# A change to a kernel

A Trainium2 kernel in raw Bass. Each change is traced through the code before it is run; then its result is given, and at the end why.

## The inputs

From the reference program:

~~~python
kernel_name = 'mk_vit_tower_d2_tok_img768_r4_787efd'
~~~

The reference program's inputs, by name, type and shape:

~~~text
x: float32 [64, 64, 64, 3]
L0_tok_W: float32 [768, 192]
L0_tok_b: float32 [192]
L0_tok_pos_emb: float32 [16, 192]
L0_attn_W_qkv: float32 [192, 576]
L0_attn_b_qkv: float32 [576]
L0_ffn_phi: float32 [4, 256, 192]
L0_ffn_w1: float32 [4, 192, 768]
L0_ffn_b1: float32 [4, 768]
L0_ffn_w2: float32 [4, 768, 192]
L0_ffn_b2: float32 [4, 192]
L1_attn_qA: float32 [192, 48]
L1_attn_qB: float32 [48, 192]
L1_attn_kA: float32 [192, 48]
L1_attn_kB: float32 [48, 192]
L1_attn_vA: float32 [192, 48]
L1_attn_vB: float32 [48, 192]
L1_attn_o_w: float32 [192, 192]
L1_ffn_Wg: float32 [192, 4]
L1_ffn_bg: float32 [4]
L1_ffn_Wge: float32 [4, 192, 8]
L1_ffn_bge: float32 [4, 8]
L1_ffn_W1: float32 [32, 192, 768]
L1_ffn_b1: float32 [32, 768]
L1_ffn_W2: float32 [32, 768, 192]
L1_ffn_b2: float32 [32, 192]
~~~

## The kernel

This version passes the check below. Parts that the changes do not touch are left out, as marked.

~~~python
import numpy as np
import concourse.bass as bass
from concourse import mybir
from contextlib import ExitStack
F32 = mybir.dt.float32
BF16 = mybir.dt.bfloat16
U32 = mybir.dt.uint32
I32 = mybir.dt.int32
ACT = mybir.ActivationFunctionType
ALU = mybir.AluOpType
AX = mybir.AxisListType
P = 128
IMAGES, PATCHES, D = 64, 16, 192
TOKENS = IMAGES * PATCHES
TILES = TOKENS // P
TILE_IMAGES = P // PATCHES
KD, NKD = 96, 2
PATCH_CHUNKS = 768 // P
EPS = 1e-5
BIG = float(2.0 ** 100)
SLOT_E, SLOTS, HID = 4, 256, 768
ALL_SLOTS = SLOT_E * SLOTS
SLOT_CHUNKS = ALL_SLOTS // P
HC = HID // P
HALF = HID // 2
# ... lines 26 to 33 left out
TOPK = 4
MOE_TILES = (TOPK * TOKENS + EXPERTS * (P - 1)) // P
LANE_BITS = 7
KQ = 64
ROW = D + KQ + TOPK
TOPK_SHIFT = TOKENS.bit_length() - 1
class Chain:
    def __init__(self, eng, sem, base=0, turn=None):
        self.eng, self.sem, self.base, self.n, self.turn = eng, sem, base, 0, turn
    def after(self, ins):
        self.n += 1
        ins.then_inc(self.sem, 1)
        self.eng.wait_ge(self.sem, self.base + self.n)
        if self.turn is not None:
            self.eng.sem_inc(self.turn, 1)
class Scope(ExitStack):
    ended = []
    def __init__(self, nc, stage):
        super().__init__()
        self.nc, self.stage = nc, stage
    def sb(self, name, shape, dt=F32):
        return self.enter_context(self.nc.sbuf_tensor(f"{self.stage}_{name}", shape, dt))
    def ps(self, name, shape, dt=F32):
        return self.enter_context(self.nc.psum_tensor(f"{self.stage}_{name}", shape, dt))
    def sem(self, name):
        sem = self.nc.alloc_semaphore(f"{self.stage}_{name}")
        Scope.ended.append(sem)
        return sem
    @staticmethod
    def retire(nc):
        nc.clear_and_free_semaphores(Scope.ended)
        nc.all_engine_barrier()
        Scope.ended = []
    def block(self):
        return self.enter_context(self.nc.Block())
# ... lines 69 to 77 stand in the diff
        acc = [s.ps(f"acc{i}", [P, 512]) for i in range(TILES)]
        w_in = [s.sem(f"w_in{j}") for j in range(PATCH_CHUNKS)]
        rows_in, bias_ready, acc_ready, h_done = (s.sem(n) for n in ("rows_in", "bias_ready", "acc_ready", "h_done"))
        block = s.block()
        @block.sync
        def _(sp):
# ... lines 84 to 89 stand in the diff
        @block.scalar
        def _(act):
            act.dma_start(g.ident[:], g.d_ident).then_inc(g.ident_in, 16)
            act.dma_start(pos[:], pos_rows).then_inc(rows_in, 16)
            act.dma_start(tokb[:], tok_b_rows).then_inc(rows_in, 16)
        @block.tensor
        def _(pe):
            pe.wait_ge(g.ident_in, 16)
            keep_busy(pe, g, acc[-1], 6)
            for j in range(PATCH_CHUNKS):
                pe.wait_ge(w_in[j], 32)
                for i in range(TILES):
                    mm = pe.matmul(acc[i][:, 0:D], x_sb[:, j, i * P:(i + 1) * P], w_sb[:, j, :],
                                   start=(j == 0), stop=(j == PATCH_CHUNKS - 1))
                    if j == PATCH_CHUNKS - 1:
                        mm.then_inc(acc_ready, 1)
        @block.vector
        def _(dve):
            dve.wait_ge(rows_in, 32)
            dve.tensor_tensor(pos[:], pos[:], tokb[:], ALU.add).then_inc(bias_ready, 1)
            dve.wait_ge(bias_ready, 1)
            for i in range(TILES):
                dve.wait_ge(acc_ready, i + 1)
                dve.tensor_tensor(g.h[:, i, :], acc[i][:, 0:D], pos[:], ALU.add).then_inc(h_done, 1)
            dve.wait_ge(h_done, TILES)
def layernorm(nc, g, stage, banks=None, loads=(), loaded=None):
    with Scope(nc, stage) as s:
# ... lines 117 to 120 left out
        stats_ready, mv_ready, step, var_ready, sd_ready, xn_ready, t_ready, xnT_done = (
            s.sem(n) for n in ("stats_ready", "mv_ready", "step", "var_ready", "sd_ready", "xn_ready", "t_ready", "xnT_done"))
        block = s.block()
        @block.sync
        def _(sp):
            for dst, src in loads:
                sp.dma_start(dst, src).then_inc(loaded, 16)
        @block.vector
        def _(dve):
# ... lines 130 to 136 left out
            dve.tensor_scalar(ve[:], mv[:, :, 1], EPS, None, ALU.add).then_inc(var_ready, 1)
# ... lines 138 to 144 left out
            for i in range(TILES):
                dve.tensor_scalar(g.xn[:, i, :], g.h[:, i, :], r[:, i:i + 1], nmr[:, i:i + 1],
                                  ALU.mult, ALU.add).then_inc(xn_ready, 1)
        @block.tensor
        def _(pe):
            pe.wait_ge(g.ident_in, 16)
            keep_busy(pe, g, psT[-1], 16)
            for i in range(TILES):
                pe.wait_ge(xn_ready, i + 1)
                for k in range(NKD):
                    at = (i % 2 * NKD + k) * P
# ... lines 156 to 158 left out
        def _(act):
            act.wait_ge(var_ready, 1)
            act.activation(sd[:], ve[:], ACT.Sqrt).then_inc(sd_ready, 1)
            for j in range(TILES // 2):
                act.wait_ge(t_ready, 2 * j + 2)
                for k in range(NKD):
                    src = psT[j][0:KD, :].rearrange("p (i k c) -> p i k c", i=2, k=NKD)[:, :, k, :]
                    dst = g.xnT[:, k, 2 * j * P:(2 * j + 2) * P].rearrange("p (i c) -> p i c", i=2)
                    act.activation(dst, src, ACT.Copy).then_inc(xnT_done, 1)
HEADS_U = 6
KEYS_DEEP = 3
class Attend:
    def __init__(self, s, g, units, scale, rows, heads_per_group):
        self.s, self.g, self.units, self.scale = s, g, units, scale
        self.qT = s.sb("qT", [rows, 2, TOKENS])
        self.kT = s.sb("kT", [KD, 2, TOKENS])
        self.kTm = s.sb("kTm", [rows, KEYS_DEEP, HEADS_U, P])
        self.hm = s.sb("hm", [KD, heads_per_group])
        self.v = s.sb("v", [P, TILES, D])
        self.nmax, self.rsum, self.rinv = (s.sb(n, [P, 2, HEADS_U]) for n in ("nmax", "rsum", "rinv"))
        self.prob = s.sb("prob", [P, 2, HEADS_U, P])
        self.probT = s.sb("probT", [P, 2, HEADS_U, P])
        self.sc = [s.ps(f"sc{i}", [P, 2, 512]) for i in range(2)]
        self.pt = [s.ps(f"pt{i}", [P, 512]) for i in range(2)]
        self.av = [s.ps(f"av{i}", [P, 512]) for i in range(2)]
        (self.km_pool, self.km_dve, self.sc_ready, self.max_raw, self.max_ready, self.exp_done, self.rinv_ready,
         self.pt_ready, self.ptc_act, self.ptc_dve, self.av_ready, self.av_done) = (
            s.sem(n) for n in ("km_pool", "km_dve", "sc_ready", "max_raw", "max_ready", "exp_done", "rinv_ready",
                               "pt_ready", "ptc_act", "ptc_dve", "av_ready", "av_done"))
    def scores(self, pe, u, operands):
        pe.wait_ge(self.km_pool, u + 1)
        pe.wait_ge(self.km_dve, u + 1)
        if u >= 2:
            pe.wait_ge(self.exp_done, HEADS_U * (u - 1))
        for b in range(2):
            q, k = operands(u, b)
            mm = pe.matmul(self.sc[u % 2][:, b, 0:3 * P], q, k, start=True, stop=True)
        mm.then_inc(self.sc_ready, 1)
    def transposes(self, pe, u):
        if u >= 1:
            pe.wait_ge(self.ptc_act, u)
            pe.wait_ge(self.ptc_dve, u)
        for hd in range(HEADS_U):
            tr = pe.transpose(self.pt[hd // 4][:, (hd % 4) * P:(hd % 4 + 1) * P], self.prob[:, u % 2, hd, :], self.g.ident[:])
        tr.then_inc(self.pt_ready, 1)
    def wait_values(self, pe, u):
        pe.wait_ge(self.ptc_act, u + 1)
        pe.wait_ge(self.ptc_dve, u + 1)
        if u >= 2:
            pe.wait_ge(self.av_done, u - 1)
    def exps(self, act, u, heads):
        if heads[0] == 0:
            act.wait_ge(self.max_ready, u + 1)
            if u >= 2:
                act.wait_ge(self.pt_ready, u - 1)
                act.wait_ge(self.rinv_ready, u - 1)
        for hd in heads:
            act.activation(self.prob[:, u % 2, hd, :], self.sc[u % 2][:, hd // 3, (hd % 3) * P:(hd % 3 + 1) * P], ACT.Exp,
                           bias=self.nmax[:, u % 2, hd:hd + 1], scale=self.scale,
                           accum_out=self.rsum[:, u % 2, hd:hd + 1]).then_inc(self.exp_done, 1)
    def leave_act(self, act, u):
        act.wait_ge(self.pt_ready, u + 1)
        if u >= 2:
            act.wait_ge(self.av_ready, u - 1)
        act.activation(self.probT[:, u % 2, 0:4, :], self.pt[0][:].rearrange("p (h c) -> p h c", h=4), ACT.Copy
                       ).then_inc(self.ptc_act, 1)
    def leave_dve(self, dve, u):
        dve.wait_ge(self.pt_ready, u + 1)
        if u >= 2:
            dve.wait_ge(self.av_ready, u - 1)
        dve.tensor_copy(self.probT[:, u % 2, 4:6, :], self.pt[1][:, 0:2 * P].rearrange("p (h c) -> p h c", h=2)
                        ).then_inc(self.ptc_dve, 1)
    def maximum(self, dve, u):
        dve.wait_ge(self.sc_ready, u + 1)
        if u >= 2:
            dve.wait_ge(self.exp_done, HEADS_U * (u - 1))
        b = u % 2
        dve.tensor_reduce(self.nmax[:, b, :].rearrange("p (a h) -> p a h", a=2),
                          self.sc[b][:, :, 0:3 * P].rearrange("p a (h c) -> p a h c", h=3), AX.X, ALU.max, negate=True
                          ).then_inc(self.max_raw, 1)
        dve.wait_ge(self.max_raw, u + 1)
        dve.tensor_scalar(self.nmax[:, b, :], self.nmax[:, b, :], self.scale, None, ALU.mult).then_inc(self.max_ready, 1)
    def inverse(self, dve, u):
# ... lines 242 to 362 stand in the diff
    KM = KD + TILE_IMAGES + PATCHES
    UNITS = TILES
    with Scope(nc, "at1") as s:
        wa, wva = s.sb("wa", [KD, NKD, QK_RANK]), s.sb("wva", [KD, NKD, RANK])
        wb, wvb = s.sb("wb", [QK_RANK, 2, D]), s.sb("wvb", [RANK, D])
        wr = s.sb("wr", [QK_RANK, 2, D])
        ow = s.sb("ow", [KD, NKD, D])
        low, low_v = s.sb("low", [QK_RANK, TOKENS]), s.sb("low_v", [RANK, TOKENS])
        cosT, sinT = (s.sb(n, [KD, 512]) for n in ("cosT", "sinT"))
        rope = s.sb("rope", [KD, 2, 2, 512])
        oT = s.sb("oT", [KD, 2, 2, P])
        t = Attend(s, g, UNITS, 1.0 / float(np.sqrt(DH)), KM, GH)
        w_in, rot_ready, low_ready, low_done, qk_ready, cs_done, rope_done, v_ready, v_done, oT_ready, o_ready, prob_ready, step = (
            s.sem(n) for n in ("w_in", "rot_ready", "low_ready", "low_done", "qk_ready", "cs_done", "rope_done", "v_ready",
                               "v_done", "oT_ready", "o_ready", "prob_ready", "step"))
        banks = [t.sc[0][:, 0], t.sc[0][:, 1], t.sc[1][:, 0], t.sc[1][:, 1], t.pt[0][:], t.pt[1][:], t.av[0][:], t.av[1][:]]
        loads = [(ow[:], a["o_w"]), (t.hm[:], a["head_mask1"]), (cosT[:], a["cosT"]), (sinT[:], a["sinT"])]
        loads += [(wa[:], a["qkA"]), (wb[:], a["qkB"]), (wva[:], a["vA"]), (wvb[:], a["vB"])]
        loads += [(t.qT[KD:KM, b, :], a["mask_q"]) for b in range(2)]
        loads += [(t.kTm[KD:KM, b, :, :], a["mask_k"]) for b in range(KEYS_DEEP)]
        layernorm(nc, g, "ln2", banks[0:4], loads, w_in)
        block = s.block()
        def keys(eng, u, heads, sem):
            if u >= KEYS_DEEP:
                eng.wait_ge(t.sc_ready, u - KEYS_DEEP + 1)
            for j in heads:
                op = eng.tensor_scalar(t.kTm[0:KD, u % KEYS_DEEP].rearrange("p (g h) c -> p g h c", g=2)[:, :, j, :],
                                       t.kT[:, :, u * P:(u + 1) * P], t.hm[:, j:j + 1], None, ALU.mult)
            op.then_inc(sem, 1)
        parts = [(x, grp, half) for x in range(2) for grp in range(2) for half in range(2)]
        @block.tensor
        def _(pe):
            pe.wait_ge(w_in, 16 * len(loads))
            for n in range(4):
                first, half = (wa, wva)[n // 2], n % 2
                for k in range(NKD):
                    mm = pe.matmul(banks[n][0:first.shape[2], :], first[:, k, :], g.xnT[:, k, half * 512:(half + 1) * 512],
                                   start=(k == 0), stop=(k == NKD - 1))
                mm.then_inc(low_ready, 1)
            pe.wait_ge(rot_ready, 4)
            for n, (x, grp, half) in enumerate(parts):
# ... lines 404 to 406 left out
                for r, m in enumerate((wb, wr)):
                    mm = pe.matmul(banks[2 * (n % 4) + r][0:KD, :], m[:, x, grp * KD:(grp + 1) * KD],
                                   low[:, half * 512:(half + 1) * 512], start=True, stop=True)
                mm.then_inc(qk_ready, 1)
            for i in range(TILES):
                pe.wait_ge(cs_done, 2 * (5 + i // 2))
                pe.matmul(banks[i][:, 0:D], low_v[:, i * P:(i + 1) * P], wvb[:], start=True, stop=True).then_inc(v_ready, 1)
            def operands(u, b):
                return t.qT[:, b, u * P:(u + 1) * P], t.kTm[:, u % KEYS_DEEP, 3 * b:3 * b + 3, :]
            def values(u):
                t.wait_values(pe, u)
                for hd in range(HEADS_U):
                    grp, j = hd // GH, hd % GH
                    mm = pe.matmul(t.av[u % 2][j * DH:(j + 1) * DH, grp * P:(grp + 1) * P], t.v[:, u, hd * DH:(hd + 1) * DH],
                                   t.probT[:, u % 2, hd, :], start=True, stop=True)
                mm.then_inc(t.av_ready, 1)
            def project(u):
                pe.wait_ge(oT_ready, u + 1)
                for k in range(NKD):
                    mm = pe.matmul(t.av[u % 2][:, 256:256 + D], oT[:, u % 2, k, :], ow[:, k, :],
                                   start=(k == 0), stop=(k == NKD - 1))
                mm.then_inc(o_ready, 1)
            pe.wait_ge(v_done, TILES)
# ... lines 430 to 444 left out
        def _(act):
            for n in range(4):
                dst, half = (low, low_v)[n // 2], n % 2
                act.wait_ge(low_ready, n + 1)
                act.activation(dst[:, half * 512:(half + 1) * 512], banks[n][0:dst.shape[0], :], ACT.Copy).then_inc(low_done, 1)
            for i in range(TILES):
                act.wait_ge(v_ready, i + 1)
                act.activation(t.v[:, i, :], banks[i][:, 0:D], ACT.Copy).then_inc(v_done, 1)
            def leave_values(u):
                act.wait_ge(t.av_ready, u + 1)
                if u >= 2:
                    act.wait_ge(o_ready, u - 1)
                act.activation(oT[:, u % 2, :, :], t.av[u % 2][0:KD, 0:2 * P].rearrange("p (g c) -> p g c", g=2), ACT.Copy
                               ).then_inc(oT_ready, 1)
# ... lines 459 to 470 left out
        def _(pool):
            pool.wait_ge(rope_done, len(parts))
            pool.wait_ge(w_in, 16 * len(loads))
# ... lines 474 to 476 left out
        def _(dve):
            c = Chain(dve, step)
            dve.wait_ge(w_in, 16 * len(loads))
            for x in range(2):
                src = wb[:, x, :].rearrange("p (h r d) -> p h r d", h=HEADS_U, r=2)
                dst = wr[:, x, :].rearrange("p (h r d) -> p h r d", h=HEADS_U, r=2)
                dve.tensor_scalar(dst[:, :, 0, :], src[:, :, 1, :], -1.0, None, ALU.mult).then_inc(rot_ready, 1)
                dve.tensor_copy(dst[:, :, 1, :], src[:, :, 0, :]).then_inc(rot_ready, 1)
            for n, (x, grp, half) in enumerate(parts):
                dst = (t.qT[0:KD] if x == 0 else t.kT[:])[:, grp, half * 512:(half + 1) * 512]
                dve.wait_ge(qk_ready, n + 1)
                if n >= 2:
                    dve.wait_ge(rope_done, n - 1)
                dve.tensor_tensor(rope[:, n % 2, 0, :], banks[2 * (n % 4)][0:KD, :], cosT[:], ALU.mult).then_inc(cs_done, 1)
                dve.tensor_tensor(rope[:, n % 2, 1, :], banks[2 * (n % 4) + 1][0:KD, :], sinT[:], ALU.mult).then_inc(cs_done, 1)
                dve.wait_ge(cs_done, 2 * n + 2)
                dve.tensor_tensor(dst, rope[:, n % 2, 0, :], rope[:, n % 2, 1, :], ALU.add).then_inc(rope_done, 1)
            def finish(u):
                dve.wait_ge(o_ready, u + 1)
                dve.tensor_tensor(g.h[:, u, :], g.h[:, u, :], t.av[u % 2][:, 256:256 + D], ALU.add).then_inc(t.av_done, 1)
# ... lines 497 to 515 left out
def slot_weights(nc, g, CT, Dn, zn):
    with Scope(nc, "slw") as s:
# ... lines 518 to 526 left out
            s.sem(n) for n in ("step", "cl_ready", "lg_ready", "cmax_ready", "cexp_ready", "rz_ready", "cw_ready", "tp_ready",
                               "ct_done", "dl_ready", "dsub_ready", "dexp_ready", "dsum_ready", "dn_done"))
# ... lines 529 to 538 left out
        def _(pe):
# ... lines 540 to 544 left out
            def logits(i):
                if i >= 2:
                    pe.wait_ge(lg_ready, i - 1)
                for half in range(2):
                    for k in range(NKD):
                        mm = pe.matmul(cl[:, i % 2, half, :], g.xnT[:, k, i * P:(i + 1) * P],
# ... lines 551 to 568 left out
        def _(act):
            def leave(i):
                act.wait_ge(cl_ready, i + 1)
                if i >= 2:
                    act.wait_ge(dl_ready, i - 1)
                    act.wait_ge(cmax_ready, i - 1)
                act.activation(lg[:, i % 2, :].rearrange("p (a c) -> p a c", a=2), cl[:, i % 2], ACT.Copy).then_inc(lg_ready, 1)
# ... lines 576 to 605 left out
            def maximum(i):
                dve.wait_ge(lg_ready, i + 1)
                dve.tensor_reduce(nmax[:, i % 2:i % 2 + 1], lg[:, i % 2], AX.X, ALU.max, negate=True).then_inc(cmax_ready, 1)
# ... lines 609 to 632 left out
    for at, copies in RUNS:
        rows = slice(at * PATCHES, (at + copies) * PATCHES)
# ... lines 635 to 640 left out
def hidden_pieces(nc, g, Dn, b1, b2_rows, pieces, b_dram):
    WIDE = SLOT_E * HID
    ALL = WIDE + ALL_SLOTS
# ... lines 644 to 649 left out
        b_in, step, g_ready, one, rest1, two, three, b_done, g_out = (
            s.sem(n) for n in ("b_in", "step", "g_ready", "one", "rest1", "two", "three", "b_done", "g_out"))
# ... lines 652 to 736 left out
def slot_experts(nc, g, CT, zn, pieces):
    OPS, WIDTH, BANKS = 6, 1024, 2
    BLOCKS = HID // 32
# ... lines 740 to 742 left out
    with Scope(nc, "sle") as s:
        H = s.sb("H", [P, 2, SLOT_CHUNKS * HID])
        cw = s.sb("cw", [P, 2, SLOT_CHUNKS, 2 * PATCHES])
        acc = s.sb("acc", [P, D])
        UT = s.sb("UT", [P, 2, BLOCKS, P])
# ... lines 748 to 750 left out
        cw_zero, cw_ready, hid_ready, gelu_done, mix_done, ut_done, y_ready, y_done, turn, step, h_done = (
            s.sem(n) for n in ("cw_zero", "cw_ready", "hid_ready", "gelu_done", "mix_done", "ut_done", "y_ready", "y_done", "turn",
                               "step", "h_done"))
# ... lines 754 to 859 left out
            def leave(pair, m, r, first):
                par, j = m // TILE_IMAGES, (m % TILE_IMAGES) // 2
                for half in range(2):
                    dve.wait_ge(mix_done, 8 * pair + 7 + half)
                    if half == 0 and j == 0 and not first:
                        dve.wait_ge(y_ready, 2 * r + par - 1)
                    dve.transpose(UT[:, par, half * (BLOCKS // 2):(half + 1) * (BLOCKS // 2), 32 * j:32 * j + 32],
                                  up[:, half, 0:HALF].rearrange("p (b c) -> p b c", c=32)).then_inc(ut_done, 1)
            def finish(t):
                c = Chain(dve, step, base=FIN * t)
                dve.wait_ge(y_ready, t + 1)
                ht = g.h[:, bass.ds(t, 1), :].rearrange("p o d -> p (o d)")
                dve.tensor_tensor(acc[:], yps[:, 0:D], ht, ALU.add).then_inc(y_done, 1)
                dve.wait_ge(y_done, t + 1)
                for e in range(SLOT_E):
                    op = dve.scalar_tensor_tensor(acc[:] if e < SLOT_E - 1 else ht, b2[:, e, :],
                                                  zn[:, bass.ds(t, 1), e:e + 1].rearrange("p o e -> p (o e)"),
                                                  acc[:], ALU.mult, ALU.add)
                    if e < SLOT_E - 1:
                        c.after(op)
                op.then_inc(h_done, 1)
# ... lines 881 to 893 left out
def route(nc, g, a, rt, xn_dram, others):
    SETS = TILES * G1 + TILES
# ... lines 896 to 910 left out
        rows, free, row_sum = s.sb("rows", [P, MOE_TILES]), s.sb("free", [P, MOE_TILES]), s.sb("row_sum", [P, 2 * MOE_TILES])
# ... lines 912 to 917 left out
        top = s.sb("top", [P, SETS])
        ev = s.sb("ev", [P, SETS])
        share = s.sb("share", [P, 2, SETS])
        part = s.sb("part", [P, 2, 2, TILES, G1])
        gate = s.sb("gate", [P, 2, 2, TILES])
        both = s.sb("both", [P, SETS, E1])
# ... lines 924 to 933 left out
        c_in, lg_ready, ones_ready, diff_ready, exp_ready, sel_ready, pos_ready, in_ready, step = (
            s.sem(n) for n in ("c_in", "lg_ready", "ones_ready", "diff_ready", "exp_ready", "sel_ready", "pos_ready",
                               "in_ready", "step"))
# ... lines 937 to 939 left out
        loads = [(wg[:], a["wgate"]), (bg[:], a["bgate_rows"]), (tri[:], a["tri"]),
                 (order[:], a["order8"]), (tri32[:].rearrange("p a b -> p (a b)"), a["tri32"]), (steps[:], a["steps"]),
                 (tile_lane[:], a["tile_no"]), (lane[:], a["lane"]), (row_tile[:], a["row_tile"]), (row_lane[:], a["row_lane"]),
                 (spare[:], a["spare"]), (own_tile[:], a["own_tile"]),
                 (rt.b1[:].rearrange("p e c -> p (e c)"), a["B1"]), (rt.b2[:], a["B2"])]
# ... lines 945 to 1087 left out
def expert_tiles(nc, g, a, rt, xn_dram, out, others):
    DEEP, BODY = 3, 9
    ROUNDS = MOE_TILES // BODY
    sums = [out, *others]
    with Scope(nc, "ext") as s:
        w1 = s.sb("w1", [P, DEEP, HC + HC // 2, P])
        w2 = s.sb("w2", [P, DEEP, HC, D])
        bias = s.sb("bias", [P, DEEP, HC])
        x = s.sb("x", [P, BODY, ROW])
        xT = s.sb("xT", [P, DEEP, 2, P])
        H = s.sb("H", [P, DEEP, HC, P])
# ... lines 1099 to 1108 left out
        xi_ready, yi_ready, xp_ready, xT_done, picked_ready, gate_done, hid_ready, bias_done, gelu_done, y_ready, y_done, turn, step = (
            s.sem(n) for n in ("xi_ready", "yi_ready", "xp_ready", "xT_done", "picked_ready", "gate_done", "hid_ready", "bias_done",
                               "gelu_done", "y_ready", "y_done", "turn", "step"))
        share_ready, shareT_done, b2_ready, h_done, first_out, merged = (
# ... lines 1113 to 1145 left out
        def _(pe):
# ... lines 1147 to 1153 left out
            def up(t, p, r, first):
# ... lines 1155 to 1163 left out
                for c in range(HC):
                    rows = slice(c % 2 * KQ, (c % 2 + 1) * KQ)
                    mm = pe.matmul(hp[q][:, c % 2, (c // 2) * P:(c // 2 + 1) * P], w1[rows, q, HC + c // 2, :], xT[rows, q, 1, :],
                                   start=False, stop=(c >= HC - 2))
                mm.then_inc(hid_ready, 1)
            def down(t, p, r):
# ... lines 1170 to 1173 left out
                for c in range(HC):
                    if c % 3 == 0:
                        pe.wait_ge(gelu_done, HC * t + c + 3)
                    mm = pe.matmul(yp[:, 0:D], H[:, q, c, :], w2[:, q, c, :], start=(c == 0), stop=(c == HC - 1))
# ... lines 1178 to 1190 left out
            for i in range(TILES):
                rows = slice(32 * (i % 4), 32 * (i % 4) + 32)
                mm = pe.matmul(b2_banks[i % 4][:, (i // 4) * D:(i // 4 + 1) * D], shareT[rows, i // 4, :], rt.b2[rows, :], start=True, stop=True)
# ... lines 1194 to 1197 left out
        def _(act):
# ... lines 1199 to 1203 left out
            def gelu(t, p, r, first, last):
# ... lines 1205 to 1213 left out
                for c in range(HC):
                    act.activation(H[:, q, c, :], hp[q][:, c % 2, (c // 2) * P:(c // 2 + 1) * P], ACT.Gelu,
                                   bias=bias[:, q, c:c + 1]).then_inc(gelu_done, 1)
            program(act, gelu)
        @block.vector
        def _(dve):
# ... lines 1220 to 1222 left out
            def leave_x(t, p, first):
# ... lines 1224 to 1227 left out
                dve.tensor_copy(xT[:, q], xp[:, 0:2 * P].rearrange("p (k c) -> p k c", k=2)).then_inc(xT_done, 1)
# ... lines 1229 to 1233 left out
                dve.tensor_reduce(gate[:, q:q + 1], picked[:, q, :], AX.X, ALU.add).then_inc(gate_done, 1)
            def leave_y(t, p, r, first):
# ... lines 1236 to 1241 left out
                dve.tensor_scalar(y[:, q, :], yp[:, 0:D], gate[:, q:q + 1], None, ALU.mult).then_inc(y_done, 1)
# ... lines 1243 to 1261 left out
            for j in range(4):
                both = g.h[:].rearrange("p (a b) d -> p a b d", a=2)[:, :, j, :]
                dve.tensor_tensor(both, both, b2_banks[j][:, 0:2 * D].rearrange("p (a d) -> p a d", a=2), ALU.add).then_inc(h_done, 1)
# ... lines 1265 to 1267 left out
        def _(pool):
# ... lines 1269 to 1273 left out
            def scatter(t, p, r, first, last):
# ... lines 1275 to 1283 left out
                pool.indirect_dma_start(out=sums[to], out_offset=bass.IndirectOffsetOnAxis(ap=yi[q][:], axis=0),
                                        in_=y[:, q, :], in_offset=None, compute_op=ALU.add).then_inc(y_out[to], 16)
            def merge(into, q):
                whole = lambda rows: rows[0:TOKENS].rearrange("(p i) d -> p (i d)", i=4)
                pool.dma_start(whole(sums[into]), whole(sums[q]), accum_op=ALU.add, max_dma_last_dim=4 * 4 * D).then_inc(merged, 16)
# ... lines 1289 to 1315 left out
        rt.b1 = s.sb("b1", [P, EXPERTS, HC])
# ... lines 1317 to 1321 left out
def build(nc, a, out):
    Scope.ended = []
    with Scope(nc, "vit") as s:
        g = Globals()
        g.h = s.sb("h", [P, TILES, D])
        g.xn = s.sb("xn", [P, TILES, D])
        g.xnT = s.sb("xnT", [KD, NKD, TOKENS])
        g.ident = s.sb("ident", [P, P])
        g.g_out = [nc.alloc_semaphore(f"pieces_out{i}") for i in range(2)]
        g.d_phi, g.d_w1, g.d_w2, g.d_ident = a["phi"], a["w1"], a["w2"], a["ident"]
        g.phi_in, g.w1_in, g.w2_in, g.ident_in, g.out_done = (nc.alloc_semaphore(n) for n in ("phi_in", "w1_in", "w2_in", "ident_in", "out_done"))
        pieces = nc.dram_tensor("pieces", (TOKENS, 3, SLOT_E * HID + ALL_SLOTS), BF16).ap()
        b_dram = nc.dram_tensor("b_pieces", (3, SLOT_E * HID), BF16).ap()
        with Scope(nc, "keep") as kept:
            g.w2 = kept.sb("w2", [P, HID // 32, D])
            g.CT = kept.sb("CT", [P, SLOT_CHUNKS, TOKENS])
            g.zn = kept.sb("zn", [P, TILES, SLOT_E])
            g.b2 = kept.sb("b2", [P, SLOT_E, D])
            g.G = kept.sb("G", [BROWS, 2, SLOT_E * HID], BF16)
            g.dT = kept.sb("dT", [BROWS, 2, ALL_SLOTS], BF16)
            g.rows_in, g.ones = kept.sem("rows_in"), kept.sem("ones")
# ... lines 1343 to 1356 stand in the diff
        routed_moe(nc, g, a, out)
def layouts(x, L0_tok_W, L0_tok_b, L0_tok_pos_emb, L0_attn_W_qkv, L0_attn_b_qkv, L0_ffn_phi, L0_ffn_w1, L0_ffn_b1,
            L0_ffn_w2, L0_ffn_b2, L1_attn_qA, L1_attn_qB, L1_attn_kA, L1_attn_kB, L1_attn_vA, L1_attn_vB, L1_attn_o_w,
            L1_ffn_Wg, L1_ffn_bg, L1_ffn_Wge, L1_ffn_bge, L1_ffn_W1, L1_ffn_b1, L1_ffn_W2, L1_ffn_b2):
    c = np.ascontiguousarray
    kd = lambda w: c(np.asarray(w).reshape(NKD, KD, -1).transpose(1, 0, 2))
    rows = lambda v: c(np.broadcast_to(np.asarray(v).reshape(1, -1), (P, np.asarray(v).size)))
    x = np.asarray(x)
    patches = x.reshape(IMAGES, 4, 16, 4, 16, 3).transpose(0, 1, 3, 2, 4, 5).reshape(TOKENS, 768)
    a = {}
    a["xT"] = c(patches.T.reshape(PATCH_CHUNKS, P, TOKENS).transpose(1, 0, 2))
    a["tokW"] = c(np.asarray(L0_tok_W).reshape(PATCH_CHUNKS, P, D).transpose(1, 0, 2))
    a["pos_rows"] = c(np.tile(np.asarray(L0_tok_pos_emb), (TILE_IMAGES, 1)))
    a["tok_b_rows"] = rows(L0_tok_b)
    a["ident"] = np.eye(P, dtype=np.float32)
    a["wqkv"] = kd(L0_attn_W_qkv)
# ... lines 1373 to 1378 stand in the diff
    q = np.arange(P)
    a["mask_q"] = c(np.tile(np.concatenate([
        (q[None, :] // PATCHES == np.arange(8)[:, None]), (q[None, :] % PATCHES == np.arange(16)[:, None])
    ]).astype(np.float32), (1, TILES)))
    mk = np.concatenate([(q[None, :] // PATCHES != np.arange(8)[:, None]),
                         (q[None, :] % PATCHES > np.arange(16)[:, None])]).astype(np.float32) * np.float32(-BIG)
    a["mask_k"] = c(np.broadcast_to(mk[:, None, :], (24, 6, P)))
    a["phi"] = kd(np.asarray(L0_ffn_phi).reshape(ALL_SLOTS, D).T)
    a["w1"] = kd(np.asarray(L0_ffn_w1).transpose(1, 0, 2).reshape(D, SLOT_E * HID))
    a["b1"] = c(np.asarray(L0_ffn_b1).reshape(P, SLOT_E * HID // P))
    a["w2"] = c(np.asarray(L0_ffn_w2).reshape(SLOT_E, HID // 32, 32, D).transpose(0, 2, 1, 3).reshape(P, HID // 32, D))
    a["b2_rows"] = rows(L0_ffn_b2)
    rank = np.asarray(L1_attn_qA).shape[1]
    both = np.zeros((D, 64 + rank), np.float32)
    both[:, :rank], both[:, 64:] = np.asarray(L1_attn_qA), np.asarray(L1_attn_kA)
    a["qkA"] = kd(both)
    a["qkB"] = np.zeros((64 + rank, 2, D), np.float32)
# ... lines 1396 to 1398 left out
    hd = 32
    inv = np.float32(1.0) / np.float32(10000.0) ** (np.arange(0, hd, 2, dtype=np.float32) / np.float32(hd))
    fr = np.outer(np.arange(PATCHES, dtype=np.float32), inv).astype(np.float32)
# ... lines 1402 to 1434 left out
~~~

## The check

Each version is built for the chip and then run in the instruction-level simulator with its race detector on. The run must end, and the outputs must be finite and agree with the reference within bounds. A version can fail by a data race, a semaphore race, a deadlock, NaN or inf, wrong values, a read of memory that it has not written, or a refusal by the build. The simulator fills memory that was never written with NaN and refuses most reads of bytes that still belong to an earlier tile.

## Change 1, to the kernel above

~~~diff
--- before.py
+++ after.py
@@ -69,9 +69,9 @@
 def keep_busy(pe, g, bank, products):
     for _ in range(products):
         pe.matmul(bank[:, 0:P], g.ident[:], g.ident[:], start=True, stop=True)
-def embed(nc, g, xT, tokW, pos_rows, tok_b_rows):
+def embed(nc, g, xT, tokW, pos_rows, tok_b_rows, loads, loaded):
     with Scope(nc, "emb") as s:
-        x_sb = s.sb("x", [P, PATCH_CHUNKS, TOKENS])
+        x_sb = g.CT[:, 0:PATCH_CHUNKS, :]
         w_sb = s.sb("w", [P, PATCH_CHUNKS, D])
         pos = s.sb("pos", [P, D])
         tokb = s.sb("tokb", [P, D])
@@ -84,6 +84,8 @@
             for j in range(PATCH_CHUNKS):
                 sp.dma_start(w_sb[:, j, :], tokW[:, j, :]).then_inc(w_in[j], 16)
                 sp.dma_start(x_sb[:, j, :], xT[:, j, :]).then_inc(w_in[j], 16)
+            for dst, src in loads:
+                sp.dma_start(dst, src).then_inc(loaded, 16)
             sp.dma_start(g.phi[:], g.d_phi).then_inc(g.phi_in, 16)
             sp.dma_start(g.w1[:], g.d_w1).then_inc(g.w1_in, 16)
             sp.dma_start(g.w2[:], g.d_w2).then_inc(g.w2_in, 16)
@@ -242,121 +244,188 @@
         dve.wait_ge(self.exp_done, HEADS_U * (u + 1))
         dve.reciprocal(self.rinv[:, u % 2, :], self.rsum[:, u % 2, :]).then_inc(self.rinv_ready, 1)
         dve.wait_ge(self.rinv_ready, u + 1)
-def attention0(nc, g, a):
-    DH, GH = 16, 6
-    KM = KD + TILE_IMAGES
-    UNITS = 2 * TILES
+class Attention0:
+    DH, HEADS, PER = 16, 12, 6
+    KM = KD + 2
+    GROUP = 32
+    GROUPS = P // GROUP
+    def __init__(self, s, g, a):
+        KM, PER, HEADS = self.KM, self.PER, self.HEADS
+        self.w = s.sb("w", [KD, NKD, 3 * D])
+        self.bias, self.hm, self.kbias = s.sb("bias", [KD, 4]), s.sb("hm", [KD, PER]), s.sb("kbias", [KD, 2 * PER])
+        self.bv = s.sb("bv", [P, D])
+        self.qT = s.sb("qT", [KM, 2, TOKENS])
+        self.v = s.sb("v", [P, TILES, HEADS, self.DH + 1])
+        self.centered, self.turned = (s.sb(n, [P, 2, HEADS, self.GROUP]) for n in ("centered", "turned"))
+        self.probT = s.sb("probT", [P, 2, HEADS, P])
+        self.top, self.rinv = (s.sb(n, [P, 2, HEADS]) for n in ("top", "rinv"))
+        self.o = s.sb("o", [P, 2, D])
+        self.kTm = [g.Dn[0:KM, 0:PER, :], g.CT[0:KM, 0:PER, :]]
+        self.w_in, self.mask_in = s.sem("w_in"), s.sem("mask_in")
+        self.loads = [(self.w[:], a["wqkv"]), (self.bias[:], a["bqk"]), (self.kbias[:], a["bk_heads"]), (self.hm[:], a["head_mask0"]),
+                      (self.bv[:], a["bv_rows"])]
+        self.mask_loads = [(self.qT[KD:KM, b, :], a["parity_q"]) for b in range(2)]
+        self.mask_loads += [(self.kTm[b][KD:KM], a["parity_k"]) for b in range(2)]
+def attention0(nc, g, t):
+    DH, HEADS, PER, KM, GROUP, GROUPS = t.DH, t.HEADS, t.PER, t.KM, t.GROUP, t.GROUPS
+    ON_ACT = PER // 2
+    ACT_OPS = (1, ON_ACT)
+    DVE_OPS = (0, PER - ON_ACT)
     with Scope(nc, "at0") as s:
-        w = s.sb("w", [KD, NKD, 3 * D])
-        bias = s.sb("bias", [KD, 4])
-        bv = s.sb("bv", [P, D])
-        o = s.sb("o", [P, 2, D // 2])
-        t = Attend(s, g, UNITS, 1.0, KM, GH)
-        w_in, qk_ready, qk_done, v_ready, v_done, step = (
-            s.sem(n) for n in ("w_in", "qk_ready", "qk_done", "v_ready", "v_done", "step"))
-        banks = [t.sc[0][:, 0], t.sc[0][:, 1], t.sc[1][:, 0], t.sc[1][:, 1], t.pt[0][:], t.pt[1][:], t.av[0][:], t.av[1][:]]
-        loads = [(w[:], a["wqkv"]), (bias[:], a["bqk"]), (bv[:], a["bv_rows"]), (t.hm[:], a["head_mask0"])]
-        loads += [(t.qT[KD:KM, b, :], a["mask_q"][0:TILE_IMAGES]) for b in range(2)]
-        loads += [(t.kTm[KD:KM, b, :, :], a["mask_k"][0:TILE_IMAGES]) for b in range(KEYS_DEEP)]
-        layernorm(nc, g, "ln0", banks[0:4], loads, w_in)
+        banks = [s.ps(f"b{i}", [P, 512]) for i in range(8)]
+        sc, qk, vp, av = banks[0:2], banks[2:4], banks[4:6], banks[6:8]
+        (qk_ready, qk_act, qk_dve, v_ready, v_done, zeroed, sc_ready, top_done, sub_done, turned, exp_done, av_ready, rinv_done,
+         o_done, h_done) = (
+            s.sem(n) for n in ("qk_ready", "qk_act", "qk_dve", "v_ready", "v_done", "zeroed", "sc_ready", "top_done", "sub_done",
+                               "turned", "exp_done", "av_ready", "rinv_done", "o_done", "h_done"))
+        layernorm(nc, g, "ln0", banks[0:4], t.mask_loads, t.mask_in)
         block = s.block()
-        def keys(eng, u, heads, sem):
-            i, grp = u // 2, u % 2
-            if u >= KEYS_DEEP:
-                eng.wait_ge(t.sc_ready, u - KEYS_DEEP + 1)
-            for hd in heads:
-                op = eng.tensor_scalar(t.kTm[0:KD, u % KEYS_DEEP, hd, :], t.kT[:, grp, i * P:(i + 1) * P],
-                                       t.hm[:, hd:hd + 1], None, ALU.mult)
-            op.then_inc(sem, 1)
+        def ops(per, n):
+            return n // 2 * sum(per) + n % 2 * per[0]
+        def group(i, j):
+            return slice(i * P + j * GROUP, i * P + (j + 1) * GROUP)
+        def keys(n):
+            half = n // 4
+            return n // 2 % 2, slice(half * 512, (half + 1) * 512)
         @block.tensor
         def _(pe):
-            pe.wait_ge(w_in, 16 * len(loads))
-            for n in range(8):
-                part, half = n // 2, n % 2
+            pe.wait_ge(t.w_in, 16 * len(t.loads))
+            def queries_and_keys(n):
+                part, half = n // 2 % 2 + 2 * (n % 2), n // 4
+                if n >= 2:
+                    pe.wait_ge(qk_act, ops(ACT_OPS, n - 1))
+                    pe.wait_ge(qk_dve, ops(DVE_OPS, n - 1))
                 for k in range(NKD):
-                    mm = pe.matmul(banks[n][0:KD, :], w[:, k, part * KD:(part + 1) * KD],
+                    mm = pe.matmul(qk[n % 2][0:KD, :], t.w[:, k, part * KD:(part + 1) * KD],
                                    g.xnT[:, k, half * 512:(half + 1) * 512], start=(k == 0), stop=(k == NKD - 1))
                 mm.then_inc(qk_ready, 1)
-            for i in range(TILES):
-                pe.wait_ge(qk_done, i + 1)
+            def values(i):
+                if i >= 2:
+                    pe.wait_ge(v_done, i - 1)
                 for k in range(NKD):
-                    mm = pe.matmul(banks[i][:, 0:D], g.xnT[:, k, i * P:(i + 1) * P], w[:, k, 2 * D:3 * D],
+                    mm = pe.matmul(vp[i % 2][:, 0:D], g.xnT[:, k, i * P:(i + 1) * P], t.w[:, k, 2 * D:3 * D],
                                    start=(k == 0), stop=(k == NKD - 1))
                 mm.then_inc(v_ready, 1)
-            def operands(u, b):
-                i, grp = u // 2, u % 2
-                return t.qT[:, grp, i * P:(i + 1) * P], t.kTm[:, u % KEYS_DEEP, 3 * b:3 * b + 3, :]
-            def values(u):
-                i, grp = u // 2, u % 2
-                t.wait_values(pe, u)
-                for hd in range(GH):
-                    at = (grp * GH + hd) * DH
-                    mm = pe.matmul(t.av[u % 2][:, hd * DH:(hd + 1) * DH], t.probT[:, u % 2, hd, :], t.v[:, i, at:at + DH],
+            def scores(i):
+                if i % 4 == 0:
+                    pe.wait_ge(qk_act, ops(ACT_OPS, i + 4))
+                    pe.wait_ge(qk_dve, ops(DVE_OPS, i + 4))
+                if i >= 2:
+                    pe.wait_ge(sub_done, i - 1)
+                for b in range(2):
+                    for j in range(GROUPS):
+                        mm = pe.matmul(sc[i % 2][j * GROUP:(j + 1) * GROUP, b * PER * GROUP:(b + 1) * PER * GROUP],
+                                       t.qT[:, b, group(i, j)], t.kTm[b][:, :, group(i, j)], start=True, stop=True)
+                mm.then_inc(sc_ready, 1)
+            def outputs(i):
+                pe.wait_ge(exp_done, GROUPS * (i + 1))
+                pe.wait_ge(v_done, i + 1)
+                if i >= 2:
+                    pe.wait_ge(o_done, i - 1)
+                for h in range(HEADS):
+                    mm = pe.matmul(av[i % 2][:, h * (DH + 1):(h + 1) * (DH + 1)], t.probT[:, i % 2, h, :], t.v[:, i, h, :],
                                    start=True, stop=True)
-                mm.then_inc(t.av_ready, 1)
-            pe.wait_ge(v_done, TILES)
-            t.scores(pe, 0, operands)
-            t.scores(pe, 1, operands)
-            for u in range(UNITS):
-                pe.wait_ge(t.exp_done, HEADS_U * (u + 1))
-                t.transposes(pe, u)
-                if u + 2 < UNITS:
-                    t.scores(pe, u + 2, operands)
-                if u >= 1:
-                    values(u - 1)
-            values(UNITS - 1)
+                mm.then_inc(av_ready, 1)
+            for n in range(4):
+                queries_and_keys(n)
+            for i in range(TILES // 2):
+                values(i)
+            pe.wait_ge(t.mask_in, 16 * len(t.mask_loads))
+            pe.wait_ge(zeroed, 2)
+            scores(0)
+            scores(1)
+            for i in range(TILES):
+                if i < 2:
+                    queries_and_keys(4 + 2 * i)
+                    queries_and_keys(5 + 2 * i)
+                if i + 2 < TILES and i != 2:
+                    scores(i + 2)
+                if i == 2:
+                    for j in range(TILES // 2, TILES):
+                        values(j)
+                    scores(i + 2)
+                outputs(i)
         @block.scalar
         def _(act):
-            act.wait_ge(w_in, 16 * len(loads))
-            for n in range(8):
-                part, half = n // 2, n % 2
+            act.wait_ge(t.w_in, 16 * len(t.loads))
+            def leave(n):
                 act.wait_ge(qk_ready, n + 1)
-                dst = (t.qT[0:KD] if part < 2 else t.kT[:])[:, part % 2, half * 512:(half + 1) * 512]
-                act.activation(dst, banks[n][0:KD, :], ACT.Identity, bias=bias[:, part:part + 1]).then_inc(qk_done, 1)
-            t.exps(act, 0, range(HEADS_U))
-            for u in range(UNITS):
-                if u + 1 < UNITS:
-                    t.exps(act, u + 1, range(HEADS_U // 2))
-                t.leave_act(act, u)
-                if u + 1 < UNITS:
-                    t.exps(act, u + 1, range(HEADS_U // 2, HEADS_U))
+                grp, cols = keys(n)
+                if n % 2 == 0:
+                    act.activation(t.qT[0:KD, grp, cols], qk[n % 2][0:KD, :], ACT.Identity, bias=t.bias[:, grp:grp + 1]).then_inc(qk_act, 1)
+                else:
+                    for hd in range(ON_ACT):
+                        act.activation(t.kTm[grp][0:KD, hd, cols], qk[n % 2][0:KD, :], ACT.Identity,
+                                       bias=t.kbias[:, grp * PER + hd:grp * PER + hd + 1], scale=t.hm[:, hd:hd + 1]).then_inc(qk_act, 1)
+            for n in range(4):
+                leave(n)
+            act.wait_ge(zeroed, 2)
+            for i in range(TILES):
+                act.wait_ge(turned, i + 1)
+                if i >= 2:
+                    act.wait_ge(av_ready, i - 1)
+                for j in range(GROUPS):
+                    rows = slice(j * GROUP, (j + 1) * GROUP)
+                    act.activation(t.probT[rows, i % 2, :, rows], t.turned[rows, i % 2], ACT.Exp).then_inc(exp_done, 1)
+                if i < 2:
+                    leave(4 + 2 * i)
+                    leave(5 + 2 * i)
         @block.gpsimd
         def _(pool):
-            pool.wait_ge(qk_done, 8)
-            pool.wait_ge(w_in, 16 * len(loads))
-            for u in range(UNITS):
-                keys(pool, u, range(GH // 2), t.km_pool)
+            pool.memset(t.probT[:], 0.0).then_inc(zeroed, 1)
+            pool.memset(t.v[:, :, :, DH:DH + 1], 1.0).then_inc(zeroed, 1)
+            for i in range(TILES):
+                pool.wait_ge(o_done, i + 1)
+                pool.tensor_tensor(g.h[:, i, :], g.h[:, i, :], t.o[:, i % 2, :], ALU.add).then_inc(h_done, 1)
+            pool.wait_ge(h_done, TILES)
         @block.vector
         def _(dve):
-            c = Chain(dve, step)
-            dve.wait_ge(w_in, 16 * len(loads))
-            for i in range(TILES):
+            dve.wait_ge(t.w_in, 16 * len(t.loads))
+            def leave_keys(n):
+                dve.wait_ge(qk_ready, n + 1)
+                grp, cols = keys(n)
+                for hd in range(ON_ACT, PER):
+                    dve.tensor_scalar(t.kTm[grp][0:KD, hd, cols], qk[n % 2][0:KD, :], t.bias[:, 2 + grp:3 + grp], t.hm[:, hd:hd + 1],
+                                      ALU.add, ALU.mult).then_inc(qk_dve, 1)
+            def leave_values(i):
                 dve.wait_ge(v_ready, i + 1)
-                dve.tensor_tensor(t.v[:, i, :], banks[i][:, 0:D], bv[:], ALU.add).then_inc(v_done, 1)
-                if i % 2 == 1 and i // 2 < KEYS_DEEP:
-                    dve.wait_ge(qk_done, 8)
-                    keys(dve, i // 2, range(GH // 2, GH), t.km_dve)
-            def finish(u):
-                i, grp = u // 2, u % 2
-                hs = g.h[:, i, grp * 96:(grp + 1) * 96]
-                dve.wait_ge(t.av_ready, u + 1)
-                dve.tensor_tensor(o[:, u % 2, :].rearrange("p (h d) -> p h d", h=GH),
-                                  t.av[u % 2][:, 0:GH * DH].rearrange("p (h d) -> p h d", h=GH),
-                                  t.rinv[:, u % 2, :].unsqueeze(2).to_broadcast([P, GH, DH]), ALU.mult).then_inc(t.av_done, 1)
-                dve.wait_ge(t.av_done, u + 1)
-                c.after(dve.tensor_tensor(hs, hs, o[:, u % 2, :], ALU.add))
-            t.maximum(dve, 0)
-            t.maximum(dve, 1)
-            for u in range(UNITS):
-                if u + KEYS_DEEP < UNITS:
-                    keys(dve, u + KEYS_DEEP, range(GH // 2, GH), t.km_dve)
-                t.inverse(dve, u)
-                t.leave_dve(dve, u)
-                if u + 2 < UNITS:
-                    t.maximum(dve, u + 2)
-                if u >= 1:
-                    finish(u - 1)
-            finish(UNITS - 1)
+                dve.tensor_tensor(t.v[:, i, :, 0:DH], vp[i % 2][:, 0:D].rearrange("p (h d) -> p h d", h=HEADS),
+                                  t.bv[:].rearrange("p (h d) -> p h d", h=HEADS), ALU.add).then_inc(v_done, 1)
+            def center(i):
+                view = sc[i % 2][:, 0:HEADS * GROUP].rearrange("p (h c) -> p h c", h=HEADS)
+                dve.wait_ge(sc_ready, i + 1)
+                dve.tensor_reduce(t.top[:, i % 2, :], view, AX.X, ALU.max).then_inc(top_done, 1)
+                dve.wait_ge(top_done, i + 1)
+                dve.tensor_tensor(t.centered[:, i % 2], view, t.top[:, i % 2, :].unsqueeze(2).to_broadcast([P, HEADS, GROUP]),
+                                  ALU.subtract).then_inc(sub_done, 1)
+                dve.wait_ge(sub_done, i + 1)
+                if i >= 2:
+                    dve.wait_ge(exp_done, GROUPS * (i - 1))
+                dve.transpose(t.turned[:, i % 2], t.centered[:, i % 2]).then_inc(turned, 1)
+            def finish(i):
+                view = av[i % 2][:, 0:HEADS * (DH + 1)].rearrange("p (h d) -> p h d", h=HEADS)
+                dve.wait_ge(av_ready, i + 1)
+                dve.reciprocal(t.rinv[:, i % 2, :], view[:, :, DH]).then_inc(rinv_done, 1)
+                if i >= 2:
+                    dve.wait_ge(h_done, i - 1)
+                dve.wait_ge(rinv_done, i + 1)
+                dve.tensor_tensor(t.o[:, i % 2, :].rearrange("p (h d) -> p h d", h=HEADS), view[:, :, 0:DH],
+                                  t.rinv[:, i % 2, :].unsqueeze(2).to_broadcast([P, HEADS, DH]), ALU.mult).then_inc(o_done, 1)
+            for n in (1, 3):
+                leave_keys(n)
+            for i in range(TILES // 2):
+                leave_values(i)
+            center(0)
+            center(1)
+            for i in range(TILES):
+                if i < 2:
+                    leave_keys(5 + 2 * i)
+                if i == 2:
+                    for j in range(TILES // 2, TILES):
+                        leave_values(j)
+                if i + 2 < TILES:
+                    center(i + 2)
+                finish(i)
 def attention1(nc, g, a):
     DH, GH, RANK = 32, 3, 48
     QK_RANK = 64 + RANK
@@ -1343,14 +1412,16 @@
             g.image_in = [kept.sem(f"image_in{i}") for i in range(2)]
             with Scope(nc, "pre") as pre:
                 g.w1 = pre.sb("w1", [KD, NKD, SLOT_E * HID])
-                Dn = pre.sb("Dn", [P, SLOT_CHUNKS, TOKENS])
+                g.Dn = pre.sb("Dn", [P, SLOT_CHUNKS, TOKENS])
                 with Scope(nc, "lgt") as lgt:
                     g.phi = lgt.sb("phi", [KD, NKD, ALL_SLOTS])
-                    embed(nc, g, a["xT"], a["tokW"], a["pos_rows"], a["tok_b_rows"])
-                    attention0(nc, g, a)
+                    with Scope(nc, "at0") as held:
+                        first = Attention0(held, g, a)
+                        embed(nc, g, a["xT"], a["tokW"], a["pos_rows"], a["tok_b_rows"], first.loads, first.w_in)
+                        attention0(nc, g, first)
                     layernorm(nc, g, "ln1")
-                    slot_weights(nc, g, g.CT, Dn, g.zn)
-                hidden_pieces(nc, g, Dn, a["b1"], a["b2_rows"], pieces, b_dram)
+                    slot_weights(nc, g, g.CT, g.Dn, g.zn)
+                hidden_pieces(nc, g, g.Dn, a["b1"], a["b2_rows"], pieces, b_dram)
             slot_experts(nc, g, g.CT, g.zn, pieces)
         Scope.retire(nc)
         attention1(nc, g, a)
@@ -1373,6 +1444,13 @@
     bq = np.asarray(L0_attn_b_qkv)
     a["bqk"] = c(bq[0:2 * D].reshape(4, KD).T)
     a["bv_rows"] = rows(bq[2 * D:])
+    a["bk_heads"] = np.zeros((KD, 2, 6), np.float32)
+    for d in range(KD):
+        a["bk_heads"][d, :, d // 16] = a["bqk"][d, 2:4]
+    a["bk_heads"] = a["bk_heads"].reshape(KD, 12)
+    own = (np.arange(TOKENS)[None, :] // PATCHES % 2 == np.arange(2)[:, None]).astype(np.float32)
+    a["parity_q"] = c(own)
+    a["parity_k"] = c(np.broadcast_to(((1 - own) * np.float32(-BIG))[:, None, :], (2, 6, TOKENS)))
     p = np.arange(KD)
     a["head_mask0"] = (p[:, None] // 16 == np.arange(6)[None, :]).astype(np.float32)
     a["head_mask1"] = (p[:, None] // 32 == np.arange(3)[None, :]).astype(np.float32)
~~~

### Trace

1. Hunks, in order.
 - `embed`: gains `loads, loaded`; `x_sb` becomes the view `g.CT[:, 0:PATCH_CHUNKS, :]`.
 - `embed` sync: five more DMAs, each adding 16 to the semaphore passed as `loaded`.
 - `Attention0`: SBUF `w, bias, hm, kbias, bv, qT, v, centered, turned, probT, top, rinv, o`; `kTm` as views of `g.Dn` and `g.CT`; semaphores `w_in`, `mask_in`.
 - `attention0`: rewritten over eight PSUM banks (`sc` 0-1, `qk` 2-3, `vp` 4-5, `av` 6-7), fifteen semaphores and four engine streams.
 - `build`: `Dn` becomes `g.Dn`; `Attention0` lives in an outer `at0` scope around `embed` and `attention0`.
 - `layouts`: `bk_heads`, `parity_q`, `parity_k`.

2. Space. The held tiles come to 4608 + 88 + 768 + 8192 + 6528 + 6144 + 12288 + 192 + 1536, about 40.3 KB per partition. The old attention held `qT, kT, kTm, v, prob, probT, w` and the rest, about 50.4 KB, on the same base. `embed` now adds 6144 on top of the held tiles. The base (globals 20992, kept 70784, `w1` 24576, `Dn` 32768, `phi` 8192) is 157312, so the `embed` peak is about 203.8 KB. The old attention peak was about 207.7 KB before layernorm's own tiles, and it fitted. Eight PSUM banks of 2 KiB fill PSUM exactly, and `embed`'s `acc` scope ends first. Space closes.

3. Names and lifetime. `g.CT` is set before the `pre` scope and `g.Dn` before `Attention0(held, g, a)`. The two nested `at0` scopes share a prefix, but the inner one makes only tensors `b0`..`b7`. The two semaphore lists do not repeat each other. A tensor and a semaphore are both called `turned`, but they come from different constructors, `sbuf_tensor` and `alloc_semaphore`. `layernorm` receives tensor handles where it had access patterns; the printed use, `psT[j][0:KD, :]`, works on a handle.

4. Does `CT` hold both patches and keys at once? PE reads `x_sb` in `embed`. DVE waits on `acc_ready` up to 8 before the block ends, so every product is complete. `mask_loads` write `CT[96:98]` only in ln0's sync stream, and keys are written in a still later block. The first consumer of the masks in `Dn` and `CT` is `scores(0)`, after `pe.wait_ge(t.mask_in, 16 * len(t.mask_loads))` = 64. Weights are waited to 80 by PE, ACT and DVE. This closes.

5. Semaphore arithmetic of queries and keys. `ops((1,3), n)` gives 0, 1, 4, 5, 8, 9, 12, 13, 16; `ops((0,3), n)` gives 0, 0, 3, 3, 6, 6, 9, 9, 12. Projection n=2 waits 1 and 0, which is `leave(0)`. n=3 waits 4 and 3, covering both engines' reads of `qk[1]`. n=7 waits 12 and 9, so `leave(5)` and `leave_keys(5)` are done. `scores(0)` waits 8 and 6, and `scores(4)` waits 16 and 12. All match the increments.

6. Deadlock walk. PE issues n=0..3, values 0..3, scores 0 and 1.
 - Trip 0: n=4 and 5 need 5 and 8 ACT ops, already made. `scores(2)` needs `sub_done` 1, from `center(0)`. ACT does the exponentials of tile 0, then `leave(4)` and `leave(5)`; DVE does `leave_keys(5)`, `center(2)`, `finish(0)`.
 - Trip 1: n=6 and 7 need 9/6 and 12/9, all supplied by trip 0.
 - Trip 2: `values(6)` needs `v_done` 5, from DVE's `leave_values(4)`, which comes before `center(4)`. `scores(4)` follows ACT's `leave(7)` in trip 1.
 - Trip 7: no new scores; `outputs(7)` waits `exp_done` 32 and `o_done` 6. No cycle exists.

7. Slot reuse. `turned` slot i%2 is rewritten after `exp_done` reaches 4(i-1), the exponentials of tile i-2. `probT` is rewritten after `av_ready` i-1. `o` is rewritten after `h_done` i-1. `rinv` is rewritten after `av_ready` i+1, and `outputs(i)` itself waited `o_done` i-1. `centered` has no direct wait from transpose(i-2) to subtract(i). Between them DVE issues reduce(i-1) and waits for `top_done` i. The Trainium skill calls VectorE's queue strict FIFO, and it states that a held or drained next op does not start until the pipe empties. A wait on a later DVE operation's completion therefore stands behind the transpose's reads. This closes.

8. Layout. `scores` takes stationary [98, 32] and moving [98, 6, 32], writing 192 columns at partitions 32j. Columns reach 384, inside one bank. Column tile 96 is legal, as the tile positions are 0/32/64/96. Every product has `start=True` and `stop=True` with no accumulation, so clearing bits does no harm. A query of parity p adds `-BIG` exactly to keys of the other parity, and each 32-token group holds two images. The block transpose gives `turned[32j+k, h, q]` = centered at query 32j+q, key k. `probT` then holds diagonal blocks over the Pool's zeros, and `v`'s column 16 holds ones. `av` has 12*17 = 204 columns, and column 16 of each head is the row sum.

9. Key values. ACT computes `hm*x + kbias`, with `kbias` non-zero only on the head's own rows. DVE computes `(x + bias)*hm`. These agree. Both of DVE's pointer scalars are fp32. The old scale was 1.0, and none is applied now.

10. Never-written reads. ACT waits `zeroed` 2 before writing `probT`; PE waits the same before `scores(0)`, hence before reading the ones. DVE writes `v[..., 0:16]` while Pool writes column 16: disjoint bytes. Pool touches only SBUF (`probT`, `v`, `o`, `g.h`).

11. PSUM banks between engines. PE never writes a bank under a reader: `sc` waits `sub_done`, `vp` waits `v_done`, `av` waits `o_done`, `qk` waits both counters. One pair remains: for odd n, `leave(n)` on ACT and `leave_keys(n)` on DVE both wait only `qk_ready` n+1 and read `qk[1][0:96]`. Neither orders the other. The Trainium skill's PSUM page says that on silicon even two reads of one bank and quadrant by these engines collide. As memory accesses these are two reads of the same bytes with no write between, so values and ordering in a simulator are unaffected unless it models read-against-read conflicts. This is the one open risk.

12. Weighing. Counts, slots, masks, shapes and space all close. The riskiest new memory reuse is keys in `CT`, closed by DVE's wait on `acc_ready` up to 8 and the block end. The remaining doubt is the shared ACT/DVE read of `qk[1]`, which would appear as a bank conflict if reads are checked against reads. The forecast is a pass, with that as the main alternative.

Verdict before the run: it passes the check (chance of passing: 66 in 100).

### Result

The version failed with a data race.

~~~text
PsumBankConflict: PSUM bank conflict (core 0): Activation READ(at0_b3) and the earlier DVE READ(at0_b3) both use PSUM bank 3, partitions 0-31, and nothing orders them: the earlier instruction is DVE instruction #43 and engine Activation is only synchronized with DVE instructions through #40.
Prior Instruction I-656 : DVE TensorScalarPtr out=[dt.float32@pre_Dn_set+5120:[[8192, 96], [1, 512]]] in=[dt.float32@at0_b3_set:[[512, 96], [1, 512]], dt.float32@at0_bias_set+2:[[4, 96], [1, 1]], dt.float32@at0_hm_set+5:[[6, 96], [1, 1]]] op0=AluOpType.add reverse0=False op1=AluOpType.mult reverse1=False apply_transpose=False is_tensor_scalar_addr=False is_scalar_tensor_tensor=False is_tensor_tensor_scan=False negate_second_output=False  update:S[at0_qk_dve]++1
Current Instruction I-561 : ACT Activation wait:S[at0_qk_ready]>=2 out=[dt.float32@pre_Dn_set:[[8192, 96], [1, 512]]] in=[dt.float32@at0_b3_set:[[512, 96], [1, 512]], dt.float32@at0_kbias_set:[[12, 96], [1, 1]], dt.float32@at0_hm_set:[[6, 96], [1, 1]], 0] func=ActivationFunctionType.Identity  update:S[at0_qk_act]++1
~~~

## Trying a fix

Step 11 of the trace found this fault. The pair is DVE `I-656` from `leave_keys(1)` and Activation `I-561` from `leave(1)`, both reading `at0_b3`, which is `qk[1]`. The repair must order each odd `n`; n = 3, 5 and 7 share the slip.

~~~diff
--- before.py
+++ after.py
@@ -355,4 +355,5 @@
                     act.activation(t.qT[0:KD, grp, cols], qk[n % 2][0:KD, :], ACT.Identity, bias=t.bias[:, grp:grp + 1]).then_inc(qk_act, 1)
                 else:
+                    act.wait_ge(qk_dve, ops(DVE_OPS, n + 1))
                     for hd in range(ON_ACT):
                         act.activation(t.kTm[grp][0:KD, hd, cols], qk[n % 2][0:KD, :], ACT.Identity,
~~~

ACT now waits for `qk_dve` 3, 6, 9 and 12 at n = 1, 3, 5 and 7, exactly the totals after `leave_keys(n)`. That function needs only `qk_ready`, and DVE reaches `leave_keys(7)` after `finish(0)`, whose exponentials ACT issued before `leave(7)`, so no cycle arises. Each later `qk_dve` increment follows a PE product that waited for the counted ones. Space is unchanged. The remaining risk is a second fault that the first one hid. Chance of passing: 86 in 100.

The patched version passed the check.

The run confirms that ordering the ACT and DVE reads of `qk[1]` at each odd `n` closes the fault without a deadlock; it was not run on a chip. The patch cures it. It gives up the overlap of the two engines' key copies within one projection and keeps the split of heads. By the same reasoning the wait could instead stand in `leave_keys`, on `qk_act` at `ops(ACT_OPS, n + 1)`, but that form was not run. No other printed place needs mending.

## Why change 1 failed

The rule that decides the case is that two engines may not use one PSUM bank and quadrant unordered, even for two reads. The message and the Trainium skill's PSUM page both give it. Before the change ACT alone evacuated the query and key projections.

A chip would be harmed if the reads overlap: the page measured `PSUM_COLLISION` and wrong data for ScalarE reads against VectorE reads.

The trace in hindsight. Step 11 cited the rule that two reads collide. It then bet that the simulator would count this only as two harmless reads. The stated check includes a race detector, so an unordered pair under a quoted bank rule was a finding, not a residual risk. Step 12 then kept it only as the main alternative to a forecast pass.

The counts in steps 2 and 5 recount correctly.

To carry over. When a change lets two engines use the same PSUM bank and quadrant, look for a wait, or a chain of waits, that orders one use after the other, or keep the two in different banks or quadrants. A shared wait on the matmul does not order two reads.
